# A change to a kernel

A Trainium2 kernel in raw Bass. Each change is traced through the code before it is run; then its result is given, and at the end why.

## The inputs

From the reference program:

~~~python
kernel_name = 'mk_metaformer_d1_conv_nchw512_r4_9ae4a3'
~~~

The reference program's inputs, by name, type and shape:

~~~text
x: float32 [16, 128, 48, 48]
L0_conv_norm_w: float32 [128]
L0_conv_norm_b: float32 [128]
L0_conv_fc1_w: float32 [128, 8]
L0_conv_fc1_b: float32 [8]
L0_conv_fc2_w: float32 [8, 128]
L0_conv_fc2_b: float32 [128]
L0_conv_Win: float32 [4, 32, 64]
L0_conv_conv_w: float32 [4, 32, 1, 3, 3]
L0_conv_conv_b: float32 [4, 32]
L0_conv_Wx: float32 [4, 10, 32]
L0_conv_Wdt: float32 [4, 32, 8]
L0_conv_dt_bias: float32 [4, 32]
L0_conv_A_log: float32 [4, 32, 1]
L0_conv_Dp: float32 [4, 32]
L0_conv_onorm_w: float32 [4, 32]
L0_conv_onorm_b: float32 [4, 32]
L0_conv_Wout: float32 [4, 32, 32]
L0_conv_proj_w: float32 [128, 128]
L0_conv_proj_b: float32 [128]
L0_conv_skip_scale: float32 [1]
L0_ffn_gate_weight: float32 [128, 16]
L0_ffn_w1: float32 [16, 128, 128]
L0_ffn_b1: float32 [16, 128]
L0_ffn_w2: float32 [16, 128, 128]
L0_ffn_b2: float32 [16, 128]
~~~

## The kernel

This version passes the check below. Parts that the changes do not touch are left out, as marked.

~~~python
from contextlib import ExitStack
import concourse.bass as bass
from concourse import mybir
ALU = mybir.AluOpType
ACT = mybir.ActivationFunctionType
AX_X = mybir.AxisListType.X
F32 = mybir.dt.float32
F32R = mybir.dt.float32r
U32 = mybir.dt.uint32
B, C, HH, WW = 16, 128, 48, 48
L = HH * WW
KD = 4
DC = C // KD
E, DFF = 16, 128
CAP = L // E * 2
R1 = C // 16
TH = 3
TL = L // TH
CH = TL // 2
CR = CH // WW
PW = WW + 2
PL = (HH + 2) * PW
SL = HH * PW
QL = L // 4
QH = QL // 2
NT = 6
TT = QL // NT
BG = 128 // E
SOFTPLUS_MAX = 40.0
MATS = ["J128", "CEN128", "CEN32", "J32", "IDENT", "WZ", "WXT", "WDTT", "WB", "WCC", "WOUT", "PROJ", "FC2"]
VECS = ["norm_w", "norm_b", "conv_b", "dt_bias", "A_log", "Dp", "onorm_w", "onorm_b", "proj_b", "fc1_b", "fc2_b",
        "skip", "eps_in", "eps_ln"]
def build_program(nc, x, mats, vecs, fc1, gate, winx, convw, w1, b1, w2, b2, out):
    x2_dram = nc.dram_tensor("x2_dram", (B, C, L), F32).ap()
    xf_parts = [nc.dram_tensor(f"xf_{n}", (B, C, L), F32).ap() for n in ("high", "low")]
    aff_dram = nc.dram_tensor("aff_dram", (B, E, L), F32).ap()
    gates_dram = nc.dram_tensor("gates_dram", (B, E, L), F32).ap()
    gate_parts = [nc.dram_tensor(f"gates_{n}", (B, E, L), F32).ap() for n in ("high", "low")]
    with ExitStack() as keep:
        def sb(name, shape, dt=F32):
            return keep.enter_context(nc.sbuf_tensor(name, shape, dt))
        psum = keep.enter_context(nc.psum_tensor("psum", [128, 8, 512], F32))
        route = Route(sb, keep.enter_context(nc.semaphore("search0")))
        mixer_phase(nc, psum, route, x, mats, vecs, fc1, gate, winx, convw, x2_dram, xf_parts, aff_dram, gates_dram, gate_parts)
        expert_phase(nc, psum, route, w1, w2, b1, b2, x2_dram, xf_parts, aff_dram, gates_dram, gate_parts, out)
def wait(eng, semaphore, value):
    if not isinstance(value, int) or value > 0:
        eng.wait_ge(semaphore, value)
def slot(psum, s):
    return psum[:, 2 * s:2 * s + 2, 0:CH]
def third(t):
    return slice(t * TL, (t + 1) * TL)
def halves(ap):
    return ap.rearrange("p (a n) -> p a n", a=2)
def done(b, t=TH - 1):
    return b * TH + (t + 1)
def in_order(k, image, c):
    if k % 2:
        image = image[:, ::-1, ::-1]
    if k >= 2:
        image = image.rearrange("p h w -> p w h")
    return image[:, c * CR:(c + 1) * CR, :]
class Route:
    BITS = 30
    STEP, INIT = 5, 2
    def __init__(self, sb, steps):
        self.steps = steps
        self.A = sb("affinities", [128, L])
        self.thr, self.cand, self.take, self.bit = (sb(n, [128, 1], U32) for n in ("thr", "cand", "take", "bit"))
        self.cnt = sb("cnt", [128, 1])
    def init(self, v, step):
        v.memset(self.thr[:], 0).then_inc(step, 1)
        v.memset(self.bit[:], 2 ** (self.BITS - 1)).then_inc(step, 1)
    def search(self, v, step, n, reached):
        base = n * self.STEP + self.INIT
        v.wait_ge(step, base)
        v.tensor_tensor(self.cand[:], self.thr[:], self.bit[:], ALU.bitwise_or).then_inc(step, 1)
        v.wait_ge(step, base + 1)
        v.tensor_scalar(reached, self.A[:], self.cand[:].bitcast(F32), 0.0, ALU.is_ge, ALU.add,
                        accum_out=self.cnt[:]).then_inc(step, 1)
        v.wait_ge(step, base + 2)
        v.tensor_scalar(self.take[:], self.cnt[:], float(CAP), self.bit[:], ALU.is_ge, ALU.mult).then_inc(step, 1)
        v.wait_ge(step, base + 3)
        v.tensor_tensor(self.thr[:], self.thr[:], self.take[:], ALU.bitwise_or).then_inc(step, 1)
        v.tensor_scalar(self.bit[:], self.bit[:], 1, None, ALU.logical_shift_right).then_inc(step, 1)
    def gates(self, v, step, stages, W, Q, gated):
        A, cnt, t = self.A[:], self.cnt[:], self.thr[:].bitcast(F32)
        n = self.INIT + self.BITS * self.STEP
        for stage in stages:
            if stage == 0:
                v.wait_ge(step, n)
                v.tensor_scalar(W, A, t, 0.0, ALU.is_gt, ALU.add, accum_out=cnt).then_inc(step, 1)
            elif stage == 1:
                v.wait_ge(step, n + 1)
                v.tensor_scalar(cnt, cnt, -1.0, float(CAP), ALU.mult, ALU.add).then_inc(step, 1)
                v.tensor_scalar(Q, A, t, None, ALU.is_equal).then_inc(step, 1)
            elif stage == 2:
                v.wait_ge(step, n + 3)
                v.tensor_tensor_scan(W, Q, Q, 0.0, ALU.add, ALU.max).then_inc(step, 1)
            elif stage == 3:
                v.wait_ge(step, n + 4)
                v.scalar_tensor_tensor(Q, W, cnt, Q, ALU.is_le, ALU.mult).then_inc(step, 1)
            elif stage == 4:
                v.wait_ge(step, n + 5)
                v.scalar_tensor_tensor(Q, A, t, Q, ALU.is_gt, ALU.add).then_inc(step, 1)
            elif stage == 5:
                v.wait_ge(step, n + 6)
# ... lines 108 to 111 left out
            else:
                v.wait_ge(step, n + 8)
                v.tensor_tensor(self.A[:].bitcast(F32R), W, Q, ALU.subtract).then_inc(gated, 1)
    def store_gates(self, sp, group, W, Q, gates_dram, gate_parts, stored):
        images = slice(group * BG, (group + 1) * BG)
        for dst, src in ((gates_dram, W), (gate_parts[0], Q), (gate_parts[1], self.A[:])):
            sp.dma_start(dst[images].rearrange("b e n -> (b e) n"), src).then_inc(stored, 16)
def mixer_phase(nc, psum, route, x, mats, vecs, fc1, gate, winx, convw, x2_dram, xf_parts, aff_dram, gates_dram,
                gate_parts):
    SEARCH_FROM = 10
    PER = route.BITS // (B - 1 - SEARCH_FROM)
    with ExitStack() as ctx:
        def sb(name, shape):
            return ctx.enter_context(nc.sbuf_tensor(name, shape, F32))
        def sem(name):
            return ctx.enter_context(nc.semaphore(name))
        m_all = sb("m_all", [128, len(MATS), 128])
        M = {n: m_all[:, i, :] for i, n in enumerate(MATS)}
        v_all = sb("v_all", [128, len(VECS)])
        V = {n: v_all[:, i:i + 1] for i, n in enumerate(VECS)}
# ... lines 132 to 141 left out
        X = [sb(f"X{i}", [128, L]) for i in range(2)]
        XS = [sb(f"XS{i}", [128, PL]) for i in range(2)]
        zsum = [sb(f"zsum{i}", [128, TH]) for i in range(2)]
        stack = sb("stack", [96, KD, SL])
        SQ = sb("SQ", [128, L])
        RS = sb("RS", [128, L])
        U = sb("U", [128, L])
        ZS = sb("ZS", [128, L])
        CLXM = sb("CLXM", [128, L])
        DH = sb("DH", [128, L])
        DA = sb("DA", [128, L])
        DU = sb("DU", [128, L])
        G = sb("G", [128, L])
        XF = G
        XF_HIGH, XF_LOW = (buf[:].bitcast(F32R) for buf in (ZS, DU))
        X2 = sb("X2", [128, L])
        se1 = sb("se1", [R1, 1])
        sex = sb("sex", [128, 1])
        s1 = sb("s1", [128, 3])
        LGT = sb("LGT", [128, QL])
# ... lines 162 to 164 left out
        names = ("consts a_loaded gates_ready gates_stored border_zero prep_exp prep_vec prep_mm prep_done x_loaded stacked x2_stored high_stored low_stored aff_stored "
# ... lines 166 to 168 left out
                 "yc_pe sq2 var2_pe ln2 rstd2 yn g "
                 "out_pe xm cen3_pe sq3 var3_pe ln3 rstd3 proj_pe pr x2 "
                 "cen4_pe sq4 var4_pe ln4 rstd4 xf xf_high xf_low "
                 "skipped dpu_pool dpu lg_pe lg_copy lgt_pe lg_max lg_sub lg_exp lg_sum lg_rec aff_ready afft_pe afft").split()
        S = {n: sem("m_" + n) for n in names}
        search = route.steps
        def run(eng, front, mid, tail, gate_of_last=None, begin_search=None):
            def pair(b0, searching, ends=False):
                for par in range(2):
                    b = b0 + par
                    last = ends and par == 1
                    mid(b, par, searching)
                    if not last:
                        front(b + 1, 1 - par)
                    tail(b, par, last, searching)
            front(0, 0)
            pair(0, False)
            if begin_search:
                with eng.Fori(1, SEARCH_FROM // 2) as i:
                    pair(i * 2, False)
                begin_search()
            with eng.Fori(SEARCH_FROM // 2 if begin_search else 1, B // 2 - 1) as i:
                pair(i * 2, True)
            pair(B - 2, True, ends=True)
            if gate_of_last:
                gate_of_last()
        def after_first(b):
            return not (isinstance(b, int) and b == 0)
        block = ctx.enter_context(nc.Block())
        @block.sync
        def _(sp):
            for dst, src in ((m_all[:], mats), (v_all[:], vecs), (fc1s[:], fc1), (gates[:, 0:E], gate),
                             (winxs[:], winx), (convws[:], convw)):
                sp.dma_start(dst, src).then_inc(S["consts"], 16)
            def load(b, par):
                sp.dma_start(X[par][:], x[b]).then_inc(S["x_loaded"], 16)
            def front(b, par):
                wait(sp, S["xs"], done(b))
                wait(sp, S["conv_pe"], b * TH)
                for j in range(3):
                    for k in range(KD):
                        sp.dma_start(stack[DC * j:DC * j + DC, k, :],
                                     XS[par][DC * k:DC * k + DC, j * PW:j * PW + SL]).then_inc(S["stacked"], 16)
            def mid(b, par, searching):
                if not (isinstance(b, int) and b == B - 1):
                    wait(sp, S["x2"], b * TH)
                    load(b + 1, 1 - par)
                if after_first(b):
                    store_affinities(b)
            def tail(b, par, last, searching):
                wait(sp, S["x2"], done(b))
                sp.dma_start(x2_dram[b], X2[:]).then_inc(S["x2_stored"], 16)
                wait(sp, S["xf_high"], done(b))
                sp.dma_start(xf_parts[0][b], ZS[:]).then_inc(S["high_stored"], 16)
                wait(sp, S["xf_low"], done(b))
                sp.dma_start(xf_parts[1][b], DU[:]).then_inc(S["low_stored"], 16)
            def store_affinities(b):
                wait(sp, S["afft"], b)
                for j in range(4):
                    sp.dma_start(aff_dram[b - 1, :, j * QL:(j + 1) * QL],
                                 LGT[32 * j:32 * j + E, :]).then_inc(S["aff_stored"], 16)
            def begin_search():
                wait(sp, S["aff_stored"], 64 * (SEARCH_FROM - 1))
                sp.dma_start(route.A[:], aff_dram[0:BG].rearrange("b e n -> (b e) n")).then_inc(S["a_loaded"], 16)
            load(0, 0)
            def gate_of_last():
                wait(sp, S["gates_ready"], 1)
                route.store_gates(sp, 0, XS[B % 2][:, 0:L], X[B % 2][:], gates_dram, gate_parts, S["gates_stored"])
                store_affinities(B)
            run(sp, front, mid, tail, gate_of_last, begin_search)
            for s in ("x2_stored", "high_stored", "low_stored"):
                wait(sp, S[s], 16 * B)
            wait(sp, S["aff_stored"], 64 * B)
            wait(sp, S["gates_stored"], 16 * 3)
        @block.gpsimd
        def _(pool):
            for i in range(2):
                nc.gpsimd.memset(XS[i][:], 0.0).then_inc(S["border_zero"], 1)
            nc.gpsimd.memset(aff[:], 0.0).then_inc(S["border_zero"], 1)
            nc.gpsimd.memset(gates[:, E:32], 0.0).then_inc(S["border_zero"], 1)
            def front(b, par):
                pass
            def mid(b, par, searching):
                wait(pool, S["low_stored"], b * 16)
                for t in range(TH):
                    wait(pool, S["delta"], done(b, t))
                    wait(pool, S["u"], done(b, t))
                    nc.gpsimd.tensor_tensor(DU[:, third(t)], DH[:, third(t)], U[:, third(t)],
                                            ALU.mult).then_inc(S["du_pool"], 1)
                for t in range(TH - 1):
                    wait(pool, S["hc"], done(b, t))
                    wait(pool, S["skipped"], b * (TH - 1) + (t + 1))
                    nc.gpsimd.tensor_tensor(DU[:, third(t)], DU[:, third(t)], CLXM[:, third(t)],
                                            ALU.add).then_inc(S["dpu_pool"], 1)
            def tail(b, par, last, searching):
                wait(pool, S["yc_pe"], done(b))
                for t in range(TH):
                    wait(pool, S["xf"], done(b, t))
                    wait(pool, S["xf_high"], done(b, t))
                    nc.gpsimd.tensor_tensor(XF_LOW[:, third(t)], XF[:, third(t)], ZS[:, third(t)],
                                            ALU.subtract).then_inc(S["xf_low"], 1)
            run(pool, front, mid, tail)
        @block.scalar
        def _(act):
            def rstd(ln, ps, b, t, out_sem, eps, scale=1.0):
                nc.scalar.activation(halves(RS[:, third(t)]), slot(psum, ps), ACT.Ln, bias=V[eps],
                                     scale=scale).then_inc(S[ln], 1)
                wait(act, S[ln], done(b, t))
                nc.scalar.activation(RS[:, third(t)], RS[:, third(t)], ACT.Exp, scale=-0.5).then_inc(S[out_sem], 1)
# ... lines 278 to 282 left out
            def norm(squares, rstds):
                squares(0)
                squares(1)
                rstds(0)
                squares(2)
                rstds(1)
                rstds(2)
            def front(b, par):
                def squares(t):
                    wait(act, S["cen1_pe"], done(b, t))
                    if after_first(b):
                        wait(act, S["var2_pe"], done(b - 1, t))
                    nc.scalar.activation(halves(SQ[:, third(t)]), slot(psum, 1 + t), ACT.Square).then_inc(S["sq1"], 1)
                def rstds(t):
                    wait(act, S["var1_pe"], done(b, t))
                    if after_first(b):
                        wait(act, S["yn"], done(b - 1, t))
                    rstd("ln1", 0, b, t, "rstd1", "eps_in", 1.0 + 1e-5)
# ... lines 301 to 306 left out
            def copy_logits(b):
                wait(act, S["lg_pe"], b)
                wait(act, S["aff_stored"], (b - 1) * 64)
                nc.scalar.activation(LGT[:].rearrange("p (a n) -> p a n", a=2), psum[:, 4:6, 0:QH],
                                     ACT.Copy).then_inc(S["lg_copy"], 1)
            def exp_logits(b):
                wait(act, S["lg_sub"], b)
                nc.scalar.activation(lg[:], lg[:], ACT.Exp).then_inc(S["lg_exp"], 1)
            def copy_affinities(b):
                wait(act, S["afft_pe"], b)
                nc.scalar.activation(LGT[:].rearrange("p (a n) -> p a n", a=2), psum[:, 4:6, 0:QH],
                                     ACT.Copy).then_inc(S["afft"], 1)
            def mid(b, par, searching):
# ... lines 320 to 338 left out
                def decay(t):
                    wait(act, S["delta"], done(b, t))
                    nc.scalar.activation(DA[:, third(t)], DH[:, third(t)], ACT.Exp, scale=a_neg).then_inc(S["decay"], 1)
                def skipped(t):
                    nc.scalar.activation(CLXM[:, third(t)], U[:, third(t)], ACT.Copy, scale=V["Dp"]).then_inc(S["skipped"], 1)
# ... lines 344 to 358 left out
                def squares(t):
                    if t == 1 and after_first(b):
                        copy_affinities(b)
                    wait(act, S["yc_pe"], done(b, t))
                    nc.scalar.activation(halves(SQ[:, third(t)]), slot(psum, 1 + t), ACT.Square).then_inc(S["sq2"], 1)
                def rstds(t):
                    wait(act, S["var2_pe"], done(b, t))
                    rstd("ln2", 0, b, t, "rstd2", "eps_ln")
                norm(squares, rstds)
            def tail(b, par, last, searching):
                for t in range(TH):
                    wait(act, S["cen3_pe"], done(b, t))
                    wait(act, *((S["var2_pe"], done(b, t)) if last else (S["var1_pe"], done(b + 1, t))))
                    nc.scalar.activation(halves(SQ[:, third(t)]), slot(psum, t), ACT.Square).then_inc(S["sq3"], 1)
                for t in range(TH):
                    wait(act, S["var3_pe"], done(b, t))
                    wait(act, *((S["yn"], done(b, t)) if last else (S["xn"], done(b + 1, t))))
                    rstd("ln3", (3, 0, 1)[t], b, t, "rstd3", "eps_ln")
                def squares(t):
                    wait(act, S["cen4_pe"], done(b, t))
                    wait(act, S["var3_pe"], done(b, t))
                    nc.scalar.activation(halves(SQ[:, third(t)]), slot(psum, 1 + t), ACT.Square).then_inc(S["sq4"], 1)
                def rstds(t):
                    wait(act, S["var4_pe"], done(b, t))
                    wait(act, S["pr"], done(b, t))
                    rstd("ln4", 0, b, t, "rstd4", "eps_ln")
# ... lines 385 to 389 left out
            def gate_of_last():
                copy_logits(B)
                exp_logits(B)
                copy_affinities(B)
            run(act, front, mid, tail, gate_of_last)
        @block.vector
        def _(dve):
            v = nc.vector
            wait(dve, S["consts"], 16 * 6)
            for dx in range(3):
                v.tensor_tensor(wconv[:, :, dx, :], winxs[:], convws[:, :, dx, :], ALU.mult).then_inc(S["prep_vec"], 1)
            v.tensor_scalar(projw[:], M["PROJ"], V["norm_w"], None, ALU.mult).then_inc(S["prep_vec"], 1)
            v.tensor_scalar(fc2_neg, V["fc2_b"], -1.0, None, ALU.mult).then_inc(S["prep_vec"], 1)
            wait(dve, S["prep_exp"], 1)
            v.tensor_scalar(a_neg, a_exp, -1.0, None, ALU.mult).then_inc(S["prep_vec"], 1)
            wait(dve, S["prep_mm"], 3)
            v.tensor_copy(wdelta[:], psum[:, 0, 0:128]).then_inc(S["prep_done"], 1)
            v.tensor_copy(projc[:], psum[:, 2, 0:128]).then_inc(S["prep_done"], 1)
            v.tensor_tensor(proj_c, psum[:, 4, 0:1], V["proj_b"], ALU.add).then_inc(S["prep_done"], 1)
            wait(dve, S["prep_vec"], 6)
            wait(dve, S["prep_done"], 3)
            wait(dve, S["border_zero"], 4)
            def interior(par, t):
                return XS[par][:].rearrange("p (h w) -> p h w", w=PW)[:, 1 + 16 * t:17 + 16 * t, 1:1 + WW]
            def rows(ap):
                return ap.rearrange("p (a h w) -> p a h w", a=2, w=WW)
            def ps_rows(s):
                return slot(psum, s).rearrange("p a (h w) -> p a h w", w=WW)
            def front(b, par):
                for t in range(TH):
                    wait(dve, S["rstd1"], done(b, t))
                    v.scalar_tensor_tensor(interior(par, t).rearrange("p (a h) w -> p a h w", a=2), ps_rows(1 + t),
                                           V["norm_w"], rows(RS[:, third(t)]), ALU.mult, ALU.mult).then_inc(S["xn"], 1)
            def mid(b, par, searching):
# ... lines 424 to 426 left out
                for t in range(TH):
                    wait(dve, S["pre_pe"], done(b, t))
                    v.tensor_scalar(halves(CLXM[:, third(t)]), slot(psum, (3, 0, 1)[t]), V["dt_bias"], SOFTPLUS_MAX,
                                    ALU.add, ALU.min).then_inc(S["clamped"], 1)
                if after_first(b):
                    shift_logits(b)
                wait(dve, S["yc_pe"], b * TH)
                def delta(t):
                    wait(dve, S["sp_ln"], done(b, t))
                    v.scalar_tensor_tensor(halves(DH[:, third(t)]), slot(psum, (3, 0, 1)[t]), V["dt_bias"],
                                           halves(CLXM[:, third(t)]), ALU.add, ALU.max).then_inc(S["delta"], 1)
                def dbu(t):
                    wait(dve, S["bc_pe"], done(b, t))
                    wait(dve, S["du_pool"], done(b, t))
                    v.tensor_tensor(halves(DU[:, third(t)]), halves(DU[:, third(t)]), slot(psum, (3, 0, 1)[t]),
                                    ALU.mult).then_inc(S["dbu"], 1)
                def scan(t):
                    wait(dve, S["decay"], done(b, t))
                    wait(dve, S["dbu"], done(b, t))
                    if t:
                        wait(dve, S["h"], done(b, t - 1))
                    v.tensor_tensor_scan(DH[:, third(t)], DA[:, third(t)], DU[:, third(t)],
                                         DH[:, t * TL - 1:t * TL] if t else 0.0, ALU.mult, ALU.add).then_inc(S["h"], 1)
                def hc(t):
                    wait(dve, S["cc_pe"], done(b, t))
                    wait(dve, S["h"], done(b, t))
                    v.tensor_tensor(halves(DU[:, third(t)]), halves(DH[:, third(t)]), slot(psum, (2, 3, 0)[t]),
                                    ALU.mult).then_inc(S["hc"], 1)
# ... lines 455 to 469 left out
                v.scalar_tensor_tensor(DU[:, third(TH - 1)], U[:, third(TH - 1)], V["Dp"], DU[:, third(TH - 1)],
                                       ALU.mult, ALU.add).then_inc(S["dpu"], 1)
                wait(dve, S["sex_exp"], b + 1)
                wait(dve, S["xm"], b * TH)
                v.tensor_scalar(s1[:, 0:1], sex[:], 1.0, None, ALU.add).then_inc(S["se_add"], 1)
                wait(dve, S["se_add"], b * 2 + 1)
                v.reciprocal(s1[:, 1:2], s1[:, 0:1]).then_inc(S["se_add"], 1)
# ... lines 477 to 480 left out
                for t in range(TH):
# ... lines 482 to 486 left out
                    v.scalar_tensor_tensor(G[:, third(t)], G[:, third(t)], V["onorm_b"], ZS[:, third(t)],
                                           ALU.add, ALU.mult).then_inc(S["g"], 1)
                if searching:
                    find_gates(b, par, range(3, 4))
            def tail(b, par, last, searching):
# ... lines 492 to 500 left out
                for t in range(TH):
# ... lines 502 to 506 left out
                    v.scalar_tensor_tensor(X2[:, third(t)], X2[:, third(t)], proj_c, X[par][:, third(t)],
                                           ALU.add, ALU.add).then_inc(S["x2"], 1)
                if searching:
                    find_gates(b, par, range(5, PER + 2 * (isinstance(b, int) and b == B - 1)))
                wait(dve, S["out_pe"], done(b))
                for t in range(TH):
                    wait(dve, S["rstd4"], done(b, t))
                    v.tensor_tensor(halves(XF[:, third(t)]), slot(psum, 1 + t), halves(RS[:, third(t)]),
                                    ALU.mult).then_inc(S["xf"], 1)
            def banks(ap):
                return ap.rearrange("p (a i) j -> p a (i j)", a=2)
            def shift_logits(b):
                wait(dve, S["lgt_pe"], b)
                lp = psum[0:TT, 4:6, 0:NT // 2 * 128].rearrange("p a (g e) -> p a g e", e=32)[:, :, :, 0:E]
                v.tensor_reduce(banks(lgst[:, 0]), lp, AX_X, ALU.max).then_inc(S["lg_max"], 1)
                wait(dve, S["lg_max"], b)
                v.tensor_tensor(lg[:].rearrange("p (a i) j e -> p a (i j) e", a=2), lp,
                                banks(lgst[:, 0]).unsqueeze(3).to_broadcast([TT, 2, NT * 2, E]),
                                ALU.subtract).then_inc(S["lg_sub"], 1)
            def affinities(b):
                wait(dve, S["lg_exp"], b)
                v.tensor_reduce(lgst[:, 1], lg[:], AX_X, ALU.add).then_inc(S["lg_sum"], 1)
                wait(dve, S["lg_sum"], b)
                v.reciprocal(lgst[:, 2], lgst[:, 1]).then_inc(S["lg_rec"], 1)
                wait(dve, S["lg_rec"], b)
                wait(dve, S["afft_pe"], b - 1)
                v.tensor_tensor(aff[:, :, :, 0:E], lg[:], lgst[:, 2].unsqueeze(3).to_broadcast([TT, NT, 4, E]),
                                ALU.mult).then_inc(S["aff_ready"], 1)
            def begin_search():
                route.init(v, search)
                wait(dve, S["a_loaded"], 16)
            def find_gates(b, par, stages):
                if isinstance(b, int) and b == B - 1:
                    route.gates(v, search, stages, XS[1 - par][:, 0:L], X[1 - par][:], S["gates_ready"])
                else:
                    for n in stages:
                        route.search(v, search, (b - SEARCH_FROM) * PER + n, DA[:])
            def gate_of_last():
                shift_logits(B)
                affinities(B)
            run(dve, front, mid, tail, gate_of_last, begin_search)
        @block.tensor
        def _(pe):
            mm = nc.tensor.matmul
            def full(s, w, src, t):
                for a in range(2):
                    last = mm(psum[:, 2 * s + a, 0:CH], w, src[:, t * TL + a * CH:t * TL + (a + 1) * CH],
                              start=True, stop=True)
                return last
# ... lines 556 to 562 left out
            def norm(centre, variance):
                centre(0)
                centre(1)
                variance(0)
                centre(2)
                variance(1)
                variance(2)
            def front(b, par):
                wait(pe, S["x_loaded"], b * 16 + 16)
                def centre(t):
                    if after_first(b):
                        wait(pe, S["yn"], done(b - 1, t))
                    full(1 + t, M["CEN128"], X[par], t).then_inc(S["cen1_pe"], 1)
                def variance(t):
                    wait(pe, S["sq1"], done(b, t))
                    if t:
                        wait(pe, S["ln1"], done(b, t - 1))
                    elif after_first(b):
                        wait(pe, S["ln2"], done(b - 1))
                    full(0, M["J128"], SQ, t).then_inc(S["var1_pe"], 1)
                norm(centre, variance)
            def logits(b):
                wait(pe, S["xf"], b * TH)
                for a in range(2):
                    for j in range(4):
                        at = j * QL + a * QH
                        last = mm(psum[32 * j:32 * j + 32, 4 + a, 0:QH], gates[:], XF[:, at:at + QH], start=True, stop=True)
                last.then_inc(S["lg_pe"], 1)
            def transpose_logits(b):
                wait(pe, S["lg_copy"], b)
                for n in range(NT):
                    bank, col = 4 + n // 3, n % 3 * 128
                    last = nc.tensor.transpose(psum[0:TT, bank, col:col + 128], LGT[:, n * TT:(n + 1) * TT], M["IDENT"])
                last.then_inc(S["lgt_pe"], 1)
            def transpose_affinities(b):
                wait(pe, S["aff_ready"], b)
                for n in range(NT):
                    bank, col = 4 + n // 3, n % 3 * TT
                    last = nc.tensor.transpose(psum[:, bank, col:col + TT], aff[:, n].rearrange("p j e -> p (j e)"),
                                               M["IDENT"][0:TT, 0:TT])
                last.then_inc(S["afft_pe"], 1)
            def mid(b, par, searching):
# ... lines 605 to 641 left out
                def spread_b(t):
                    wait(pe, S["delta"], done(b, t))
                    full((3, 0, 1)[t], M["WB"], U, t).then_inc(S["bc_pe"], 1)
                def spread_c(t):
                    if t == 0:
                        wait(pe, S["sex_exp"], b + 1)
                    else:
                        wait(pe, S["dbu"], done(b, t - 1))
                    full((2, 3, 0)[t], M["WCC"], U, t).then_inc(S["cc_pe"], 1)
# ... lines 651 to 658 left out
                def centre(t):
                    if t == 0:
                        wait(pe, S["dbu"], done(b))
                    if t == 1 and after_first(b):
                        transpose_affinities(b)
                        wait(pe, S["afft"], b)
                    if t < TH - 1:
                        wait(pe, S["dpu_pool"], b * (TH - 1) + (t + 1))
                    else:
                        wait(pe, S["dpu"], b + 1)
                    full(1 + t, M["CEN32"], DU, t).then_inc(S["yc_pe"], 1)
                def variance(t):
                    wait(pe, S["sq2"], done(b, t))
                    if t == 0:
                        wait(pe, S["hc"], done(b))
                    else:
                        wait(pe, S["ln2"], done(b, t - 1))
                    full(0, M["J32"], SQ, t).then_inc(S["var2_pe"], 1)
                norm(centre, variance)
            def tail(b, par, last_image, searching):
                wait(pe, S["g"], done(b))
                for t in range(TH):
                    wait(pe, *((S["yn"], done(b, t)) if last_image else (S["xn"], done(b + 1, t))))
                    for a in range(2):
                        for k in range(KD):
                            seq = G[:].rearrange("p (h w) -> p h w", w=WW)
                            last = mm(psum[32 * k:32 * k + 32, 2 * (1 + t) + a, 0:CH], M["WOUT"][:, 32 * k:32 * k + 32],
                                      in_order(k, seq, 2 * t + a), start=True, stop=True)
                    last.then_inc(S["out_pe"], 1)
                wait(pe, *((S["ln2"], done(b)) if last_image else (S["ln1"], done(b + 1))))
                for t in range(TH):
                    wait(pe, S["xm"], done(b, t))
                    full(t, M["CEN128"], CLXM, t).then_inc(S["cen3_pe"], 1)
                for t in range(TH):
                    wait(pe, S["sq3"], done(b, t))
                    full((3, 0, 1)[t], M["J128"], SQ, t).then_inc(S["var3_pe"], 1)
                for t in range(TH):
                    if t:
                        wait(pe, S["ln3"], done(b, t - 1))
                    full((2, 3, 0)[t], projc[:], CLXM, t).then_inc(S["proj_pe"], 1)
                def centre(t):
                    if t == 0:
                        wait(pe, S["ln3"], done(b))
                    wait(pe, S["x2"], done(b, t))
                    full(1 + t, M["CEN128"], X2, t).then_inc(S["cen4_pe"], 1)
                def variance(t):
                    wait(pe, S["sq4"], done(b, t))
                    if t == 0:
                        wait(pe, S["pr"], done(b))
                    else:
                        wait(pe, S["ln4"], done(b, t - 1))
                    full(0, M["J128"], SQ, t).then_inc(S["var4_pe"], 1)
                norm(centre, variance)
            def gate_of_last():
                logits(B)
                transpose_logits(B)
                wait(pe, S["lg_sub"], B)
                transpose_affinities(B)
            run(pe, front, mid, tail, gate_of_last)
def expert_phase(nc, psum, route, w1, w2, b1, b2, x2_dram, xf_parts, aff_dram, gates_dram, gate_parts, out):
    P = B // 2
    TP = 2 * TH
    UN = TP * E
    GROUP_P = BG // 2
    SEARCHED = 3
    PER = Route.BITS // SEARCHED
    LAG_PARTS = 1
    LAG_OUT = 3
    LAG_FIN = 4
    NH, NGB = 4, 4
    LOADS = 7
    R3 = 64 + E
    with ExitStack() as ctx:
        def sb(name, shape, dt=F32):
            return ctx.enter_context(nc.sbuf_tensor(name, shape, dt))
        def sem(name):
            return ctx.enter_context(nc.semaphore(name))
        w1p = [sb(f"w1p{i}", [128, E, DFF], F32R) for i in range(2)]
        w2p = [sb(f"w2p{i}", [128, E, C], F32R) for i in range(2)]
        b1s = sb("b1s", [128, E])
        b2s = sb("b2s", [R3, C])
        b2p = sb("b2p", [R3, C], F32R)
        W, Q = sb("W", [128, L]), sb("Q", [128, L])
        XFP = [[sb(f"xfp{t}_{i}", [128, TL], F32R) for i in range(2)] for t in range(TH)]
        X2 = [sb(f"x2{t}", [128, TL]) for t in range(TH)]
        GRP = [sb(f"grp{t}", [R3, TL], F32R) for t in range(TH)]
        GQ = [sb(f"gq{t}", [128, E // 4, TL]) for t in range(TH)]
        Hd_all = sb("hd_all", [128, NH, TL])
        Hd = [Hd_all[:, i, :] for i in range(NH)]
        HP = [[sb(f"hp{i}_{j}", [128, TL], F32R) for j in range(2)] for i in range(NH)]
        GB_all = sb("gb_all", [128, NGB, TL])
        GB = [GB_all[:, i, :] for i in range(NGB)]
        whole = [m[:].rearrange("p a n -> p (a n)")[:, 0:E * 128].rearrange("p (e n) -> p e n", e=E)
                 for m in (Hd_all, GB_all)]
        loaded, stored = [sem(f"e_loaded{t}") for t in range(TH)], [sem(f"e_stored{t}") for t in range(TH)]
        pool_turn = sem("e_pool_turn")
        w_loaded = [sem(f"e_w_loaded{n}") for n in range(2)]
        b_loaded, w_high, w_low, zeros, b2_high, b2_low = (
            sem("e_" + n) for n in ("b_loaded", "w_high", "w_low", "zeros", "b2_high", "b2_low"))
        a_loaded, gates_ready, gates_stored = sem("e_a_loaded"), sem("e_gates_ready"), sem("e_gates_stored")
        search1 = sem("e_search1")
        layer1, gelu, gates_spread, gated, high, low, layer2, fin = (
            sem("e_" + n) for n in ("layer1", "gelu", "gates_spread", "gated", "high", "low", "layer2", "fin"))
        block = ctx.enter_context(nc.Block())
        def units(eng, step, lag):
            for u in range(UN):
                step(0, u, False)
            with eng.Fori(1, P) as p:
                for u in range(UN):
                    step(p, u, False)
            for u in range(lag):
                step(P, u, True)
        def behind(p, u, lag):
            if u >= lag:
                return not (isinstance(p, int) and p == P), p, u - lag
            return not (isinstance(p, int) and p == 0), p - 1, u - lag + UN
        def thirds(p, th):
            return p * TP + (th + 1)
        def inputs(p, th):
            return (p * 2 + (th // TH + 1)) * (16 * LOADS)
        @block.sync
        def _(sp):
            def load(p, th):
                t, b = th % TH, p * 2 + th // TH
                for part, src in zip(XFP[t], xf_parts):
                    sp.dma_start(part[:].bitcast(F32), src[b, :, third(t)]).then_inc(loaded[t], 16)
                sp.dma_start(GQ[t][0:97:32, :, :],
                             gates_dram[b, :, third(t)].rearrange("(q j) n -> q j n", q=4)).then_inc(loaded[t], 16)
                for row, n in ((0, 0), (32, 0), (64, 1)):
                    sp.dma_start(GRP[t][row:row + E, :].bitcast(F32), gate_parts[n][b, :, third(t)]).then_inc(loaded[t], 16)
                sp.dma_start(X2[t][:], x2_dram[b, :, third(t)]).then_inc(loaded[t], 16)
            def store(p, th):
                t, b = th % TH, p * 2 + th // TH
                sp.wait_ge(fin, thirds(p, th))
                sp.dma_start(out[b, :, third(t)], X2[t][:]).then_inc(stored[t], 16)
                sp.wait_ge(stored[t], (b + 1) * 16)
            def pairs(first, end):
                with sp.Fori(first, end) as p:
                    for th in range(TP):
                        store(p, th - TH)
                        load(p, th)
            sp.dma_start(whole[0], w1).then_inc(w_loaded[0], 16)
            sp.dma_start(whole[1], w2).then_inc(w_loaded[1], 16)
            sp.dma_start(b1s[:], b1).then_inc(b_loaded, 16)
            sp.wait_ge(zeros, 1 + TH)
            for row in (0, 32, 64):
                sp.dma_start(b2s[row:row + E, :], b2).then_inc(b_loaded, 16)
            for t in range(TH):
                load(0, t)
            sp.dma_start(route.A[:], aff_dram[BG:B].rearrange("b e n -> (b e) n")).then_inc(a_loaded, 16)
            for t in range(TH):
                store(0, t)
                load(0, t + TH)
            pairs(1, GROUP_P)
            sp.wait_ge(gates_ready, 1)
            route.store_gates(sp, 1, W[:], Q[:], gates_dram, gate_parts, gates_stored)
            sp.wait_ge(gates_stored, 16 * 3)
            pairs(GROUP_P, P)
            for t in range(TH):
                store(P, t - TH)
        @block.gpsimd
        def _(pool):
            def step(p, u, late):
                th, e = divmod(u, E)
                if e == 0:
                    pool.wait_ge(loaded[th % TH], inputs(p, th))
                wait(pool, gated, p * UN + (u - NGB + 1))
                wait(pool, gates_spread, p * UN + u)
                pool.sem_inc(pool_turn, 1)
                q, j = divmod(e, 4)
                nc.gpsimd.partition_broadcast(GB[u % NGB], GQ[th % TH][32 * q:32 * q + 1, j, :]).then_inc(gates_spread, 1)
            pool.wait_ge(w_high, 2)
            nc.gpsimd.tensor_tensor(w2p[1][:], whole[1], w2p[0][:].bitcast(F32), ALU.subtract).then_inc(w_low, 1)
            pool.wait_ge(w_low, 2)
            units(pool, step, 0)
        @block.tensor
        def _(pe):
            def product(s, weights, parts, before=False, close=True):
                passes = [(0, 0), (0, 1), (1, 0)]
                for n, (i, j) in enumerate(passes):
                    for a in range(2):
                        last = nc.tensor.matmul(psum[:, 2 * s + a, 0:CH], weights[i], parts[j][:, a * CH:(a + 1) * CH],
                                                start=(n == 0 and not before), stop=(n == 2 and close))
                return last
            def step(p, u, late):
                if not late:
                    th, e = divmod(u, E)
                    if e == 0:
                        pe.wait_ge(loaded[th % TH], inputs(p, th))
                    wait(pe, gelu, p * UN + (u - 1))
                    product(u % 2, [w[:, e, :] for w in w1p], XFP[th % TH]).then_inc(layer1, 1)
                there, p, u = behind(p, u, LAG_OUT)
                if not there:
                    return
                th, e = divmod(u, E)
                s = 2 + th % 2
                if e == 0:
                    wait(pe, fin, thirds(p, th - 2))
                    for a in range(2):
                        nc.tensor.matmul(psum[:, 2 * s + a, 0:CH], b2p[:], GRP[th % TH][:, a * CH:(a + 1) * CH],
                                         start=True, stop=False)
                pe.wait_ge(low, p * UN + (u + 1))
                product(s, [w[:, e, :] for w in w2p], HP[u % NH], before=True, close=(e == E - 1)).then_inc(layer2, 1)
            pe.wait_ge(w_low, 2)
            pe.wait_ge(b2_low, 1)
            units(pe, step, LAG_OUT)
        @block.scalar
        def _(act):
            def step(p, u, late):
                if not late:
                    e = u % E
                    act.wait_ge(layer1, p * UN + (u + 1))
                    wait(act, low, p * UN + (u - NH + 1))
                    nc.scalar.activation(halves(Hd[u % NH]), slot(psum, u % 2), ACT.Gelu_apprx_tanh,
                                         bias=b1s[:, e:e + 1]).then_inc(gelu, 1)
                there, p, u = behind(p, u, LAG_PARTS)
                if not there:
                    return
                act.wait_ge(gated, p * UN + (u + 1))
                wait(act, layer2, p * UN + (u - NH + 1))
                nc.scalar.activation(HP[u % NH][0][:], Hd[u % NH], ACT.Copy).then_inc(high, 1)
            for n, parts in enumerate((w1p, w2p)):
                act.wait_ge(w_loaded[n], 16)
                nc.scalar.activation(parts[0][:], whole[n], ACT.Copy).then_inc(w_high, 1)
            act.wait_ge(b_loaded, 64)
            nc.scalar.activation(b2p[:], b2s[:], ACT.Copy).then_inc(b2_high, 1)
            act.wait_ge(w_low, 2)
            units(act, step, LAG_PARTS)
        @block.vector
        def _(dve):
            v = nc.vector
            def step(p0, u0, late):
                there, p, u = behind(p0, u0, LAG_FIN)
                if there and u % E == E - 1:
                    th = u // E
                    t = th % TH
                    dve.wait_ge(layer2, p * UN + (u + 1))
                    dve.wait_ge(loaded[t], inputs(p, th))
                    v.tensor_tensor(halves(X2[t][:]), slot(psum, 2 + th % 2), halves(X2[t][:]), ALU.add).then_inc(fin, 1)
                if not late:
                    dve.wait_ge(gelu, p0 * UN + (u0 + 1))
                    dve.wait_ge(gates_spread, p0 * UN + (u0 + 1))
                    v.tensor_tensor(Hd[u0 % NH], Hd[u0 % NH], GB[u0 % NGB], ALU.mult).then_inc(gated, 1)
                there, p, u = behind(p0, u0, LAG_PARTS)
                if there:
                    dve.wait_ge(high, p * UN + (u + 1))
                    v.tensor_tensor(HP[u % NH][1][:], Hd[u % NH], HP[u % NH][0][:].bitcast(F32),
                                    ALU.subtract).then_inc(low, 1)
            def pair(p, searching=False, gates=False):
                for u in range(UN):
                    step(p, u, False)
                    n, at = divmod(u, UN // PER)
                    if searching and at == 4 and n < PER:
                        route.search(v, search1, p * PER + n, Q[:])
                    if gates and at == 4 and n < 8:
                        route.gates(v, search1, [n], W[:], Q[:], gates_ready)
            for g in GRP:
                v.memset(g[:].bitcast(F32), 0.0).then_inc(zeros, 1)
            v.memset(b2s[:], 0.0).then_inc(zeros, 1)
            route.init(v, search1)
            dve.wait_ge(w_high, 1)
            v.tensor_tensor(w1p[1][:], whole[0], w1p[0][:].bitcast(F32), ALU.subtract).then_inc(w_low, 1)
            dve.wait_ge(b2_high, 1)
            rows = slice(32, 32 + E)
            v.tensor_tensor(b2p[rows, :], b2s[rows, :], b2p[rows, :].bitcast(F32), ALU.subtract).then_inc(b2_low, 1)
            dve.wait_ge(w_low, 2)
            dve.wait_ge(a_loaded, 16)
            pair(0, searching=True)
            with dve.Fori(1, SEARCHED) as p:
                pair(p, searching=True)
            pair(SEARCHED, gates=True)
            with dve.Fori(SEARCHED + 1, P) as p:
                pair(p)
            for u in range(LAG_FIN):
                step(P, u, True)
def kernel(**inputs):
    import numpy as np
    import concourse.bacc as bacc
    from concourse.bass_utils import run_bass_kernel_spmd as run
    w = {n: np.asarray(a) for n, a in inputs.items()}
    p = {n.removeprefix("L0_conv_"): a for n, a in w.items() if n.startswith("L0_conv_")}
    f = {n.removeprefix("L0_ffn_"): a for n, a in w.items() if n.startswith("L0_ffn_")}
    f32 = np.float32
    def blocks(of, rows=DC, cols=DC):
        m = np.zeros((128, 128), f32)
        for k in range(KD):
            m[k * rows:(k + 1) * rows, k * cols:(k + 1) * cols] = of(k)
        return m
# ... lines 947 to 954 left out
    m["WDTT"] = blocks(lambda k: p["Wdt"][k].T, 8, DC)
    m["WB"] = blocks(lambda k: np.broadcast_to(p["Wx"][k, 8][:, None], (DC, DC)))
    m["WCC"] = blocks(lambda k: np.broadcast_to(p["Wx"][k, 9][:, None], (DC, DC)))
    m["WOUT"] = blocks(lambda k: p["Wout"][k])
    m["PROJ"] = p["proj_w"]
    m["FC2"][:R1] = p["fc2_w"]
    vecs = np.zeros((128, len(VECS)), f32)
    for i, n in enumerate(VECS):
        if n == "skip":
            vecs[:, i] = p["skip_scale"][0]
        elif n == "eps_in":
            vecs[:, i] = 1e-5 * 1e-6
        elif n == "eps_ln":
            vecs[:, i] = 1e-5
        else:
            flat = p[n].reshape(-1)
            vecs[:len(flat), i] = flat
    winx = np.tile(p["Win"][:, :, :DC].transpose(1, 0, 2), (3, 1, 1))
    taps = p["conv_w"][:, :, 0].transpose(2, 0, 3, 1)
    convw = np.repeat(taps, DC, axis=0)
    arrays = {
        "x": w["x"].reshape(B, C, L),
        "mats": np.stack([m[n] for n in MATS], axis=1),
        "vecs": vecs,
        "fc1": p["fc1_w"],
        "gate": f["gate_weight"],
        "winx": winx,
        "convw": convw,
        "w1": f["w1"].transpose(1, 0, 2),
        "b1": f["b1"].T,
        "w2": f["w2"].transpose(1, 0, 2),
        "b2": f["b2"],
    }
    arrays = {n: np.ascontiguousarray(a) for n, a in arrays.items()}
    nc = bacc.Bacc("TRN2", target_bir_lowering=False, num_devices=1)
    args = [nc.dram_tensor("in_" + n, a.shape, mybir.dt.from_np(a.dtype), kind="ExternalInput").ap()
            for n, a in arrays.items()]
    out = nc.dram_tensor("out", (B, C, L), F32, kind="ExternalOutput").ap()
# ... lines 993 to 996 left out
~~~

## The check

Each version is built for the chip and then run in the instruction-level simulator with its race detector on. The run must end, and the outputs must be finite and agree with the reference within bounds. A version can fail by a data race, a semaphore race, a deadlock, NaN or inf, wrong values, a read of memory that it has not written, or a refusal by the build. The simulator fills memory that was never written with NaN and refuses most reads of bytes that still belong to an earlier tile.

## Change 1, to the kernel above

~~~diff
--- before.py
+++ after.py
@@ -31,7 +31,6 @@
 VECS = ["norm_w", "norm_b", "conv_b", "dt_bias", "A_log", "Dp", "onorm_w", "onorm_b", "proj_b", "fc1_b", "fc2_b",
         "skip", "eps_in", "eps_ln"]
 def build_program(nc, x, mats, vecs, fc1, gate, winx, convw, w1, b1, w2, b2, out):
-    x2_dram = nc.dram_tensor("x2_dram", (B, C, L), F32).ap()
     xf_parts = [nc.dram_tensor(f"xf_{n}", (B, C, L), F32).ap() for n in ("high", "low")]
     aff_dram = nc.dram_tensor("aff_dram", (B, E, L), F32).ap()
     gates_dram = nc.dram_tensor("gates_dram", (B, E, L), F32).ap()
@@ -41,8 +40,8 @@
             return keep.enter_context(nc.sbuf_tensor(name, shape, dt))
         psum = keep.enter_context(nc.psum_tensor("psum", [128, 8, 512], F32))
         route = Route(sb, keep.enter_context(nc.semaphore("search0")))
-        mixer_phase(nc, psum, route, x, mats, vecs, fc1, gate, winx, convw, x2_dram, xf_parts, aff_dram, gates_dram, gate_parts)
-        expert_phase(nc, psum, route, w1, w2, b1, b2, x2_dram, xf_parts, aff_dram, gates_dram, gate_parts, out)
+        mixer_phase(nc, psum, route, x, mats, vecs, fc1, gate, winx, convw, out, xf_parts, aff_dram, gates_dram, gate_parts)
+        expert_phase(nc, psum, route, w1, w2, b1, b2, xf_parts, aff_dram, gates_dram, gate_parts, out)
 def wait(eng, semaphore, value):
     if not isinstance(value, int) or value > 0:
         eng.wait_ge(semaphore, value)
@@ -715,7 +714,7 @@
                 wait(pe, S["lg_sub"], B)
                 transpose_affinities(B)
             run(pe, front, mid, tail, gate_of_last)
-def expert_phase(nc, psum, route, w1, w2, b1, b2, x2_dram, xf_parts, aff_dram, gates_dram, gate_parts, out):
+def expert_phase(nc, psum, route, w1, w2, b1, b2, xf_parts, aff_dram, gates_dram, gate_parts, out):
     P = B // 2
     TP = 2 * TH
     UN = TP * E
@@ -725,8 +724,9 @@
     LAG_PARTS = 1
     LAG_OUT = 3
     LAG_FIN = 4
+    LAG_STORE = 6
     NH, NGB = 4, 4
-    LOADS = 7
+    LOADS = 6
     R3 = 64 + E
     with ExitStack() as ctx:
         def sb(name, shape, dt=F32):
@@ -740,7 +740,9 @@
         b2p = sb("b2p", [R3, C], F32R)
         W, Q = sb("W", [128, L]), sb("Q", [128, L])
         XFP = [[sb(f"xfp{t}_{i}", [128, TL], F32R) for i in range(2)] for t in range(TH)]
-        X2 = [sb(f"x2{t}", [128, TL]) for t in range(TH)]
+        YS = [sb(f"ys{t}", [128, TL]) for t in range(TH)]
+        rows_of = sb("rows_of", [128, B, TH], U32)
+        out_rows = out.rearrange("b c (t n) -> (b c t) n", t=TH)
         GRP = [sb(f"grp{t}", [R3, TL], F32R) for t in range(TH)]
         GQ = [sb(f"gq{t}", [128, E // 4, TL]) for t in range(TH)]
         Hd_all = sb("hd_all", [128, NH, TL])
@@ -757,6 +759,7 @@
             sem("e_" + n) for n in ("b_loaded", "w_high", "w_low", "zeros", "b2_high", "b2_low"))
         a_loaded, gates_ready, gates_stored = sem("e_a_loaded"), sem("e_gates_ready"), sem("e_gates_stored")
         search1 = sem("e_search1")
+        rows_ready = sem("e_rows_ready")
         layer1, gelu, gates_spread, gated, high, low, layer2, fin = (
             sem("e_" + n) for n in ("layer1", "gelu", "gates_spread", "gated", "high", "low", "layer2", "fin"))
         block = ctx.enter_context(nc.Block())
@@ -786,16 +789,12 @@
                              gates_dram[b, :, third(t)].rearrange("(q j) n -> q j n", q=4)).then_inc(loaded[t], 16)
                 for row, n in ((0, 0), (32, 0), (64, 1)):
                     sp.dma_start(GRP[t][row:row + E, :].bitcast(F32), gate_parts[n][b, :, third(t)]).then_inc(loaded[t], 16)
-                sp.dma_start(X2[t][:], x2_dram[b, :, third(t)]).then_inc(loaded[t], 16)
-            def store(p, th):
-                t, b = th % TH, p * 2 + th // TH
+            def freed(p, th):
                 sp.wait_ge(fin, thirds(p, th))
-                sp.dma_start(out[b, :, third(t)], X2[t][:]).then_inc(stored[t], 16)
-                sp.wait_ge(stored[t], (b + 1) * 16)
             def pairs(first, end):
                 with sp.Fori(first, end) as p:
                     for th in range(TP):
-                        store(p, th - TH)
+                        freed(p, th - TH)
                         load(p, th)
             sp.dma_start(whole[0], w1).then_inc(w_loaded[0], 16)
             sp.dma_start(whole[1], w2).then_inc(w_loaded[1], 16)
@@ -807,7 +806,7 @@
                 load(0, t)
             sp.dma_start(route.A[:], aff_dram[BG:B].rearrange("b e n -> (b e) n")).then_inc(a_loaded, 16)
             for t in range(TH):
-                store(0, t)
+                freed(0, t)
                 load(0, t + TH)
             pairs(1, GROUP_P)
             sp.wait_ge(gates_ready, 1)
@@ -815,10 +814,15 @@
             sp.wait_ge(gates_stored, 16 * 3)
             pairs(GROUP_P, P)
             for t in range(TH):
-                store(P, t - TH)
+                sp.wait_ge(stored[t], B * 16)
         @block.gpsimd
         def _(pool):
-            def step(p, u, late):
+            def add_to_out(p, th):
+                t, b = th % TH, p * 2 + th // TH
+                pool.wait_ge(fin, thirds(p, th))
+                nc.gpsimd.indirect_dma_start(out_rows, bass.IndirectOffsetOnAxis(rows_of[:, b, t:t + 1], 0), YS[t][:], None,
+                                             compute_op=ALU.add).then_inc(stored[t], 16)
+            def step(p, u):
                 th, e = divmod(u, E)
                 if e == 0:
                     pool.wait_ge(loaded[th % TH], inputs(p, th))
@@ -827,10 +831,18 @@
                 pool.sem_inc(pool_turn, 1)
                 q, j = divmod(e, 4)
                 nc.gpsimd.partition_broadcast(GB[u % NGB], GQ[th % TH][32 * q:32 * q + 1, j, :]).then_inc(gates_spread, 1)
+                there, p, u = behind(p, u, LAG_STORE)
+                if there and u % E == E - 1:
+                    add_to_out(p, u // E)
+            nc.gpsimd.iota(rows_of[:], [[C * TH, B], [1, TH]], base=0, channel_multiplier=TH).then_inc(rows_ready, 1)
+            pool.wait_ge(rows_ready, 1)
             pool.wait_ge(w_high, 2)
             nc.gpsimd.tensor_tensor(w2p[1][:], whole[1], w2p[0][:].bitcast(F32), ALU.subtract).then_inc(w_low, 1)
             pool.wait_ge(w_low, 2)
-            units(pool, step, 0)
+            for p in range(P):
+                for u in range(UN):
+                    step(p, u)
+            add_to_out(P - 1, TP - 1)
         @block.tensor
         def _(pe):
             def product(s, weights, parts, before=False, close=True):
@@ -893,8 +905,8 @@
                     th = u // E
                     t = th % TH
                     dve.wait_ge(layer2, p * UN + (u + 1))
-                    dve.wait_ge(loaded[t], inputs(p, th))
-                    v.tensor_tensor(halves(X2[t][:]), slot(psum, 2 + th % 2), halves(X2[t][:]), ALU.add).then_inc(fin, 1)
+                    wait(dve, stored[t], (p * 2 + th // TH) * 16)
+                    v.tensor_copy(halves(YS[t][:]), slot(psum, 2 + th % 2)).then_inc(fin, 1)
                 if not late:
                     dve.wait_ge(gelu, p0 * UN + (u0 + 1))
                     dve.wait_ge(gates_spread, p0 * UN + (u0 + 1))
~~~

### Trace

1. The diff, hunk by hunk.
- `x2_dram` goes. `mixer_phase` receives `out` in that position, so its `x2_dram[b]` store lands in `out[b]`.
- `expert_phase` loses the `x2_dram` parameter. `LAG_STORE = 6` is new, and `LOADS` goes from 7 to 6.
- SBUF: `X2[t]` becomes `YS[t]` of the same shape. `rows_of` [128,16,3] U32 and the view `out_rows` are new.
- Semaphore `rows_ready` is new.
- Sync: the X2 load goes, `store` becomes `freed` (a wait on `fin` only), and the tail waits on `stored[t]`.
- GpSimd: an `iota`, `add_to_out` (an indirect accumulating DMA), and a Python loop in place of `units`.
- Vector: the wait on `loaded[t]` becomes one on `stored[t]`, and the add becomes a `tensor_copy` into `YS[t]`.

2. Who writes `out` before the first accumulate reads it? The mixer's sync queue does `sp.dma_start(x2_dram[b], X2[:]).then_inc(S["x2_stored"], 16)` for all 16 images. Before its block closes it waits for `16 * B` = 256 on `x2_stored`. The Trainium skill's DMA page says the full increment means that the data has landed. The expert engines start in a second block, and the first accumulate also needs `fin`, which needs `loaded`, which comes from the sync engine that made this wait. Every byte of `out` therefore holds x2 before any add to it.

3. Are the row numbers right? `out.rearrange("b c (t n) -> (b c t) n", t=TH)` has 16*128*3 = 6144 rows of 768 floats, with row = b*384 + c*3 + t. The iota gives channel*3 + 384*i + j. For b=0, t=0, partition 0 it is 0; for b=7, t=1, partition 5 it is 2688+15+1 = 2704; for b=15, t=2, partition 127 it is 5760+381+2 = 6143, the last row. `rows_of[:, b, t:t + 1]` is one index per partition, matching the 128 rows of `YS[t]`. No index repeats within a DMA, which is the skill's condition for an accumulating scatter. `pool.wait_ge(rows_ready, 1)` closes the read after the iota.

4. Can two accumulates touch the same bytes? Each (b,t) pair is issued once, and rows of different pairs are disjoint. Adds of neighbouring thirds may overlap in time, since the pool does not wait on `stored`. The skill's warning concerns two accesses to the same bytes. A detector that charged the whole `out_rows` view to each indirect DMA would see an overlap; the actual rows do not overlap, and nothing printed decides how it accounts for them. On the addresses this closes, with that reservation.

5. Semaphore `loaded`. A load now issues two XFP parts, one GQ and three GRP transfers, 6 in all, and `inputs` gives multiples of 96. For p=0, th=0 that is 96; for th=3 (same t, image 1) 192; for p=7, th=5 it is 16*96 = 1536. These match the issued increments. The next load on t follows `freed`, which waits on `fin` of the previous third, and that lies behind both the PE and the pool use. The waits cannot be met by mixed increments.

6. Did removing `store` take away protection of XFP, GRP or GQ? `freed(p, th - TH)` keeps `sp.wait_ge(fin, thirds(p, th))`. At p=1, th=0 it waits for fin = 6-3+1 = 4, the third whose slot 0 is to be refilled. That `fin` follows `layer2` of the last unit, and PE completes matmuls in order, so the XFP and GRP reads are finished. GQ was read by broadcasts that `gates_spread` certified to Vector before the products. The dropped waits on `stored` guarded only X2, which sync no longer loads.

7. YS hand-off. Vector executes `wait(dve, stored[t], (p * 2 + th // TH) * 16)`. For image 0 the value is 0 and is skipped, correctly, since YS has had no reader. For image 1 it is 16; for image 15 it is 240. Each says that all earlier adds from this slot have landed. The copy then increments `fin`, and the pool waits on `thirds(p, th)` before its DMA. Successive DMAs on one `stored[t]` are separated by that Vector wait, so only one is in flight per semaphore. The DMA page's warning about sharing is met.

8. Could the pool and Vector lock each other? Take the first third, ending at unit 15. The pool at u=21 first broadcasts, needing `gated` 18 and `gates_spread` 21, then waits for fin 1. Vector produces fin 1 at step 19, before its product 19. That needs `layer2` 16, which PE issues at step 18 after `low` 16, and Vector makes that at step 16. The broadcasts needed up to unit 18 were issued long before the pool blocks at 21. Vector's `stored` wait for the same slot comes at unit 63+4, while the add was issued at pool unit 21. No cycle.

9. Pair boundaries and the end. With p=1, u=5, `behind` gives (0, 95), so the add is third 5 of pair 0, waiting for fin 6. At p=0 it returns False. At p=7 the last add inside the loop is u=85, for unit 79, third 4. `add_to_out(P - 1, TP - 1)` then waits for fin 48, made by Vector's late step u=3. That late step needs no pool broadcast. Per t there are 16 adds, so `stored[t]` ends at 256 = `B * 16`, the final sync wait. No store is missed.

10. Operands and arithmetic. An accumulating and indirect DMA belongs to GpSimd (SWDGE) per the skill, and here both ends are F32 in SBUF and DRAM, without a cast. Vector reads one PSUM tensor and writes SBUF; PE reuses the bank only after `fin`, two thirds later. The sum is the same fp32 x2 plus product, each element added once. `step(p, u)` is called with two arguments by its own loop only. `rows_of` adds 192 bytes; X2 to YS is even. The call spelling of `indirect_dma_start` follows its listed argument order, with `compute_op` beyond it.

11. Weighing. No ordering or counting fault follows from the printed lines. The riskiest new access is the accumulate into `out`: it is closed by the `x2_stored` wait for 256 and by disjoint rows from the iota. What remains is how the detector accounts for an indirect destination, a possible rather than shown failure. The forecast is a pass.

Verdict before the run: it passes the check (chance of passing: 77 in 100).

### Result

The version failed with a data race.

~~~text
RaceCondition: Serialization hazard (Pool instruction with Q7 core 0 reading SBUF partitions 32-47 then Pool instruction with Q7 core 2 reading SBUF partitions 32-47): the earlier instruction is Pool instruction #162 and engine Pool is only synchronized with Pool instructions through #161 when the current instruction issues; two Q7 cores both reading, or both writing, the same 16 SBUF partitions at the same time can corrupt data and hang the Pool engine (seen on trn2 hardware). Make the Pool engine wait for the earlier instruction's completion before it issues the current one.
Earlier instruction:
I-5124 :  PL PartitionBroadcast out=[dt.float32@gb_all_set+768:[[3072, 128], [1, 768]]] in=[dt.float32@gq1_set+99072:[[3072, 1], [1, 768]]] isa_opcode=240 verify=True op_name=PartitionBroadcast _channels=128  update:S[e_gates_spread]++1
Current instruction:
I-5128 :  PL DMACopy out=[dt.float32@out_set:[[768, 6144], [1, 768]]] in=[dt.float32@ys0_set:[[768, 128], [1, 768]], dt.uint32@rows_of_set:[[48, 128], [1, 1]], R[Pool_last_index_5126]] queue=qPoolDynamic mode=Copy oob_is_err=True cce_op=AluOpType.add single_packet=False ant_dge_precooked=False  update:S[e_stored0]+=16
~~~

## Trying a fix

The earlier instruction, #162, writes `GB[1]` from `GQ[1]` row 32: it is the broadcast of unit 21 (e = 5, q = 1, j = 1). Its Q7 core 0 reads partitions 32-47. The pool has waited only for `gates_spread` 21, the broadcasts through unit 20. `behind` then gives unit 15, and `add_to_out` waits for `fin` 1, which does not cover broadcast 22. The new `indirect_dma_start`, whose core 2 reads partitions 32-47, issues beside it. A repair must wait for every broadcast issued: thirds times E plus LAG_STORE, here 22, capped at 768 for the last add. The reverse slip is printed too: the next broadcast waits for `gates_spread`, never for this DMA. Waiting for `stored[t]` inside `add_to_out` closes that side for every call.

~~~diff
--- before.py
+++ after.py
@@ -821,6 +821,8 @@
                 t, b = th % TH, p * 2 + th // TH
                 pool.wait_ge(fin, thirds(p, th))
+                pool.wait_ge(gates_spread, min(thirds(p, th) * E + LAG_STORE, P * UN))
                 nc.gpsimd.indirect_dma_start(out_rows, bass.IndirectOffsetOnAxis(rows_of[:, b, t:t + 1], 0), YS[t][:], None,
                                              compute_op=ALU.add).then_inc(stored[t], 16)
+                pool.wait_ge(stored[t], (b + 1) * 16)
             def step(p, u):
                 th, e = divmod(u, E)
~~~

Each add now starts after all issued broadcasts and ends before the next one. The counts are reachable: 22 at the first add, 768 at the last, and 16 per image on each `stored[t]`. Neither wait needs a later pool instruction, so no deadlock follows. The adds are also serial, which removes the doubt over a destination charged as all of `out`. What remains is a hidden fault in the indirect accumulate itself, such as its row numbers; a pass is likely. Chance of passing: 85 in 100.

The patched version passed the check.

The run confirms that the broadcast and the add were the unordered pair and that the counts 22 to 768 and 16 per image are reachable; the patched version was not run on a chip. The patch cures the fault with real waits. It gives up the overlap of an add, until its data has landed, with later broadcasts and other adds. Neither wait was tested alone.

## Why change 1 failed

The rule that decides the case comes from the message: two Q7 cores must not read the same 16 partitions at once, even where neither writes. The Trainium skill's GPSIMD page adds that consecutive Pool instructions are no barrier between cores. Before the change each broadcast waited for all earlier ones, and no other Pool work stood among them. A chip would be at risk too: the hazard is real on trn2.

The trace in hindsight. Step 8 stood at the spot and asked only about deadlock: "The pool at u=21 first broadcasts, needing `gated` 18 and `gates_spread` 21, then waits for fin 1." Its numbers are right, but no step asked whether that broadcast had completed when the DMA was issued. Step 10 checked which engine may issue the indirect DMA and did not look at its order against the Pool instructions beside it. Step 11's "No ordering or counting fault follows from the printed lines" is therefore false.

The printed code shows the gap: between the new DMA and the broadcast before it stands only `pool.wait_ge(fin, thirds(p, th))`. The source slice `GQ[th % TH][32 * q:32 * q + 1, j, :]` starts at partition 32 for q=1 while `rows_of[:, b, t:t + 1]` starts at 0, so the core maps differ.

Step 4's doubt about the detector's view of `out_rows` was not what fired. The patched version does not settle it, since its wait on `stored[t]` puts each add after the one before.

To carry over. When a Pool instruction, a GpSimd DMA included, is inserted among others, look for pairs in which different Q7 cores both read, or both write, the same 16 partitions, as can happen where operands start at different partitions. In each such pair the later instruction needs a wait for the completion of the earlier one, or an explicit Pool drain between the two, on both sides of the inserted instruction.
